# A change to a kernel

A Trainium2 kernel in raw Bass for eight cores. Each change is traced through the code before it is run; then its result is given, and at the end why.

## The inputs

From the reference program:

~~~python
kernel_name = 'mk_recurrent_d1_jaxref_1024_0d6967'
def setup_inputs(seed: int = 0):
    np.random.seed(seed)
    _w = jnp.asarray
    def _L0_attn_setup():
        import jax, jax.numpy as jnp
        import numpy as np
        import math
        D_MODEL = 1024
        N_HEADS = 16
        D_HEAD = D_MODEL // N_HEADS
        DECAY_MAX = 0.99
        LN_EPS = 1e-05
        def _decay_mask(S):
            i = jnp.arange(S, dtype=jnp.float32)[:, None]
            j = jnp.arange(S, dtype=jnp.float32)[None, :]
            diff = i - j
            return jnp.where(diff >= 0, jnp.power(jnp.float32(DECAY_MAX), diff), 0.0)
        key = jax.random.key(seed)
        ks = jax.random.split(key, 12)
        B, S = (2, 2048)
        x = jax.random.normal(ks[0], (B, S, D_MODEL), dtype=jnp.float32)
        def w(k):
            return jax.random.normal(k, (D_MODEL, D_MODEL), dtype=jnp.float32) * 0.02
        return {'x': x, 'Wq': w(ks[1]), 'bq': jnp.zeros((D_MODEL,), jnp.float32), 'Wk': w(ks[2]), 'bk': jnp.zeros((D_MODEL,), jnp.float32), 'Wv': w(ks[3]), 'bv': jnp.zeros((D_MODEL,), jnp.float32), 'Wg': w(ks[4]), 'bg': jnp.zeros((D_MODEL,), jnp.float32), 'Wo': w(ks[5]), 'bo': jnp.zeros((D_MODEL,), jnp.float32), 'gamma': jnp.ones((D_MODEL,), jnp.float32), 'beta': jnp.zeros((D_MODEL,), jnp.float32)}
    _L0_attn_in = _L0_attn_setup()
    def _L0_ffn_setup():
        import jax, jax.numpy as jnp
        import numpy as np
        N_EMBD = 1024
        N_STATE = 4096
        key = jax.random.key(seed)
        k_x, k_w1, k_b1, k_w2, k_b2 = jax.random.split(key, 5)
        x = jax.random.normal(k_x, (4, 2048, N_EMBD), dtype=jnp.float32)
        w1 = jax.random.normal(k_w1, (N_EMBD, N_STATE), dtype=jnp.float32) * (1.0 / np.sqrt(N_EMBD))
        b1 = jax.random.normal(k_b1, (N_STATE,), dtype=jnp.float32) * 0.02
        w2 = jax.random.normal(k_w2, (N_STATE, N_EMBD), dtype=jnp.float32) * (1.0 / np.sqrt(N_STATE))
        b2 = jax.random.normal(k_b2, (N_EMBD,), dtype=jnp.float32) * 0.02
        return {'x': x, 'w1': w1, 'b1': b1, 'w2': w2, 'b2': b2}
    _L0_ffn_in = _L0_ffn_setup()
    _d = {
        "L0_attn_x": _L0_attn_in["x"],
        "L0_attn_Wq": _L0_attn_in["Wq"],
        "L0_attn_bq": _L0_attn_in["bq"],
        "L0_attn_Wk": _L0_attn_in["Wk"],
        "L0_attn_bk": _L0_attn_in["bk"],
        "L0_attn_Wv": _L0_attn_in["Wv"],
        "L0_attn_bv": _L0_attn_in["bv"],
        "L0_attn_Wg": _L0_attn_in["Wg"],
        "L0_attn_bg": _L0_attn_in["bg"],
        "L0_attn_Wo": _L0_attn_in["Wo"],
        "L0_attn_bo": _L0_attn_in["bo"],
        "L0_attn_gamma": _L0_attn_in["gamma"],
        "L0_attn_beta": _L0_attn_in["beta"],
        "L0_ffn_w1": _L0_ffn_in["w1"],
        "L0_ffn_b1": _L0_ffn_in["b1"],
        "L0_ffn_w2": _L0_ffn_in["w2"],
        "L0_ffn_b2": _L0_ffn_in["b2"],
    }
    _x0 = _d["L0_attn_x"]
    _d["L0_attn_x"] = jax.random.normal(jax.random.fold_in(jax.random.key(seed), 1), (2, 8192, 1024), dtype=_x0.dtype)
    del _x0
    return _d
~~~

## The kernel

This version passes the check below. Parts that the changes do not touch are left out, as marked.

~~~python
import numpy as np
import ml_dtypes
from contextlib import ExitStack
import concourse.bass as bass
import concourse.mybir as mybir
from concourse.bass_utils import run_bass_kernel_spmd
F32 = mybir.dt.float32
BF16 = mybir.dt.bfloat16
I32 = mybir.dt.int32
AF = mybir.ActivationFunctionType
ALU = mybir.AluOpType
D = 0.99
SEG = 2048
PRE = 3072
CH = 128
NC = SEG // CH
NPT = PRE // 128
NPP = NPT // 2
DM = 1024
NDM = DM // 128
NH, DH = 16, 64
NP = NH // 2
DFF = 4096
NDH = DFF // 128
EPS = 1e-5
MAGIC = 0x5f3759df
D128 = float(D ** 128)
NGF = 4
C_SQ, C_SUM, C_KD, C_EPS, C_BQ, C_BK, C_B1, C_TRI, C_ID = 0, 26, 27, 28, 29, 37, 45, 77, 205
NCC = C_ID + 64
def build_nc():
    nc = bass.Bass("TRN2", target_bir_lowering=False, dynamic_dma_scratch_size=8192)
    xseg = nc.dram_tensor("xseg", [128, NC * DM], F32, kind="ExternalInput")
    xpre = nc.dram_tensor("xpre", [128, NPT * DM], F32, kind="ExternalInput")
    cst = nc.dram_tensor("cst", [128, NCC], F32, kind="ExternalInput")
    Wq = nc.dram_tensor("Wq", [128, NDM * DM], F32, kind="ExternalInput")
    Wk = nc.dram_tensor("Wk", [128, NDM * DM], F32, kind="ExternalInput")
    Wv = nc.dram_tensor("Wv", [128, NDM * DM], F32, kind="ExternalInput")
    Wg = nc.dram_tensor("Wg", [128, NDM * DM], F32, kind="ExternalInput")
    Wo = nc.dram_tensor("Wo", [128, NDM * DM], F32, kind="ExternalInput")
    w1 = nc.dram_tensor("w1", [128, NDH * DM], F32, kind="ExternalInput")
    w2 = nc.dram_tensor("w2", [128, NDH * DM], F32, kind="ExternalInput")
    bkv = nc.dram_tensor("bkv", [128, 2 * DM], F32, kind="ExternalInput")
    bgb = nc.dram_tensor("bgb", [128, 3 * DM], F32, kind="ExternalInput")
    bob = nc.dram_tensor("bob", [128, DM], F32, kind="ExternalInput")
    b2b = nc.dram_tensor("b2b", [128, DM], F32, kind="ExternalInput")
    out = nc.dram_tensor("out", [SEG, DM], F32, kind="ExternalOutput")
    s_scr = nc.dram_tensor("s_scr", [SEG, DM], F32, kind="Internal")
    w1b = nc.dram_tensor("w1b", [128, 24 * DM], BF16, kind="Internal")
    w2b = nc.dram_tensor("w2b", [128, NDH * DM], BF16, kind="Internal")
    st = ExitStack()
    def SB(name, shape, dtype):
        return st.enter_context(nc.sbuf_tensor(name, shape, dtype))
    def PS(name, n):
        return st.enter_context(nc.psum_tensor(name, [128, n], F32))
    def SEM(name):
        return st.enter_context(nc.semaphore(name))
    W3 = SB("W3", [128, 24576], BF16)
    WGO = SB("WGO", [128, 16384], BF16)
    W1A = SB("W1A", [128, 8192], BF16)
    xnT = SB("xnT", [128, 16384], BF16)
    AB = SB("AB", [128, 16384], BF16)
    HB = SB("HB", [128, 16384], BF16)
    EB = SB("EB", [128, 5120], F32)
    cS = SB("cS", [128, NCC], F32)
# ... lines 66 to 75 left out
    ident = cS[:, C_ID:C_ID + 64].bitcast(BF16)
    tri4 = cS[:, C_TRI:C_TRI + 128].unsqueeze(1).broadcast_to([128, 4, 128])
    def Wv_(dm, c0, n): return W3[:, 1024 * dm + c0:1024 * dm + c0 + n]
    def Wk_(dm, c0, n): return W3[:, 8192 + 1024 * dm + c0:8192 + 1024 * dm + c0 + n]
    def Wq_(dm, c0, n): return W3[:, 16384 + 1024 * dm + c0:16384 + 1024 * dm + c0 + n]
    def Wg_(dm, c0, n): return WGO[:, 1024 * dm + c0:1024 * dm + c0 + n]
    def Wo_(dm, c0, n): return WGO[:, 8192 + 1024 * dm + c0:8192 + 1024 * dm + c0 + n]
    def XH(j, c0, n):
        if j < 8:
            return W3[:, 16384 + 1024 * j + c0:16384 + 1024 * j + c0 + n]
        return WGO[:, 1024 * (j - 8) + c0:1024 * (j - 8) + c0 + n]
    def MS(at, c0, n): return W1A[:, 1024 * at + c0:1024 * at + c0 + n]
    def w1_(k, dm):
        if k < 8:
            return W1A[:, 1024 * k + 128 * dm:1024 * k + 128 * dm + 128]
        return W3[:, 1024 * (k - 8) + 128 * dm:1024 * (k - 8) + 128 * dm + 128]
    def w2_(lt, c0):
        if lt < 16:
            return WGO[:, 1024 * lt + c0:1024 * lt + c0 + 512]
        return AB[:, 1024 * (lt - 16) + c0:1024 * (lt - 16) + c0 + 512]
    def xnT_(dm, t0, n):
        return xnT[:, 2048 * dm + t0:2048 * dm + t0 + n]
    xnT3 = xnT[:, :].rearrange("p (d n) -> p d n", n=2048)
    MS3 = W1A[:, :].rearrange("p (b n) -> p b n", n=1024)
    Qb = [AB[:, 0:1024], AB[:, 1024:2048]]
    Kt = [AB[:, 2048:3072], AB[:, 3072:4096]]
    Kpad = AB[:, 4096:6144]
    Kp4 = Kpad.rearrange("p (h two n) -> p h two n", two=2, n=128)
    Vb = [AB[:, 6144:7168], AB[:, 7168:8192]]
    Pb = [AB[:, 8192:8704], AB[:, 8704:9216]]
    xnb = AB[:, 9216:10240]
    Gb = AB[:, 10240:12288].bitcast(F32)
    GG = AB[:, 14336:16384].bitcast(F32)
# ... lines 109 to 115 left out
    sstg = [EB[:, 1024:2048], AB[:, 12288:14336].bitcast(F32)]
    As = EB[:, 2048:2560].bitcast(BF16)
    AsT = EB[:, 2560:3072].bitcast(BF16)
    S = EB[:, 3072:3584]
    S3 = S.rearrange("p (h n) -> p h n", n=64)
    Sbd = EB[:, 3584:4096].bitcast(BF16)
    Sbd3 = Sbd.rearrange("p (h n) -> p h n", n=128)
    boS = EB[:, 4096:5120]
    xpb = ([HB[:, 4096:8192].bitcast(F32), HB[:, 0:4096].bitcast(F32)]
           + [AB[:, 4096 * k:4096 * k + 4096].bitcast(F32) for k in range(4)]
           + [EB[:, 0:2048], EB[:, 2048:4096]]
           + [xnT[:, 4096 * k:4096 * k + 4096].bitcast(F32) for k in range(4)])
    TP = [AB[:, 10240 + 1024 * k:11264 + 1024 * k] for k in range(6)] + [
# ... lines 129 to 136 left out
    ring = [PS("ring%d" % k, 512) for k in range(4)]
    psc = PS("psc", 1024)
    pR = PS("pR", 1024)
    ringb = [k[:, :].bitcast(BF16) for k in ring]
    bank = [ring[0][:, :], ring[1][:, :], ring[2][:, :], ring[3][:, :],
            psc[:, 0:512], psc[:, 512:1024], pR[:, 0:512], pR[:, 512:1024]]
    (U_K0, U_K1, U_G0, U_G1, U_V0, U_V1, U_Q0, U_AT, U_Q1, U_XT, U_KT, U_O0, U_O1) = range(13)
    def slot(i, u):
        return (13 * i + u) % 4
    def hslot(k):
        return (13 * NC + (k + 4 if k < 2 else k + 5 if k < 3 else k + 7 if k < 6
                           else k + 8 if k < 7 else k + 10)) % 4
    l_cst, l_bkv, l_bg, l_bo = SEM("consts_in"), SEM("bkv_in"), SEM("bgb_in"), SEM("bo_in")
    l_b2 = SEM("b2_in")
    l_xp = [SEM("xpre%d_in" % k) for k in range(NPP)]
    l_x0 = SEM("xpre_first_in")
    l_xs = [SEM("xseg0_in"), SEM("xseg1_in")]
    l_wv, l_wk, l_wq, l_wg, l_wo = (SEM("wv_in"), SEM("wk_in"), SEM("wq_in"), SEM("wg_in"),
                                    SEM("wo_in"))
    l_w1a, l_w1c, l_w2c = SEM("w1a_in"), SEM("w1_cast"), SEM("w2_cast")
    l_w1r, l_w2g, l_w2o, l_w2h = SEM("w1r_in"), SEM("w2g_in"), SEM("w2o_in"), SEM("w2h_in")
    l_ss = [SEM("s0_stored"), SEM("s1_stored")]
# ... lines 159 to 167 left out
    p_o = SEM("o_summed")
    p_sc, p_pv = SEM("scores_summed"), SEM("retained_summed")
    p_su = SEM("su_summed")
    p_kt, p_xt, p_at = SEM("k_transposed"), SEM("xn_transposed"), SEM("as_transposed")
# ... lines 172 to 178 left out
    d_zs, d_tp = SEM("z_ready"), SEM("tp_evicted")
    d_bk = SEM("bkd_ready")
    d_k, d_v, d_g = SEM("k_ready"), SEM("v_ready"), SEM("g_evicted")
    d_m = SEM("masked")
    d_su = SEM("state_ready")
    d_t, d_as = SEM("centred"), SEM("as_ready")
# ... lines 185 to 187 left out
    a_xn, a_xt, a_at = SEM("xn_ready"), SEM("xnT_ready"), SEM("asT_ready")
    a_q, a_kt, a_sb, a_sig, a_o = (SEM("q_ready"), SEM("kpad_ready"), SEM("sbd_ready"),
                                   SEM("sigmoid_ready"), SEM("o_evicted"))
    a_h, a_th = SEM("gelu_ready"), SEM("tanh_ready")
    g_ms, g_mb = SEM("zeroed"), SEM("mb_ready")
    g_gg, g_gb, g_s = SEM("gg_ready"), SEM("gb_ready"), SEM("s_ready")
    def sp_prog(e):
        def xpre_pair(pr):
            e.dma_start(out=xpb[pr], in_=xpre[:, 2048 * pr:2048 * pr + 2048]
                        ).then_inc(l_xp[pr], 16)
# ... lines 198 to 202 left out
        def x_chunk(c):
            e.dma_start(out=xg[c % 2], in_=xseg[:, 1024 * c:1024 * c + 1024]
                        ).then_inc(l_xs[c % 2], 16)
        e.wait_ge(a_xh, 2)
        x_chunk(0)
        x_chunk(1)
        e.wait_ge(a_xn, 1)
        x_chunk(2)
        for i in range(NC + 2):
            if i + 3 < NC:
                e.wait_ge(a_xn, i + 2)
                x_chunk(i + 3)
            if i == NC:
                e.wait_ge(p_q, 2 * NC)
                e.wait_ge(l_w1c, 16 * 6)
                e.dma_start(out=W3[:, :], in_=w1b[:, :]).then_inc(l_w1r, 16)
                e.wait_ge(p_g, 2 * NC)
                e.wait_ge(l_w2c, 16 * 8)
                e.dma_start(out=WGO[:, 0:8192], in_=w2b[:, 0:8192]).then_inc(l_w2g, 16)
            if i >= 2:
                o = i - 2
                e.wait_ge(g_s, o + 1)
                e.dma_start(out=s_scr[128 * o:128 * o + 128, :], in_=sstg[o % 2]).then_inc(l_ss[o % 2], 16)
        e.wait_ge(d_as, NC)
        e.wait_ge(p_pv, 4 * NC)
        e.wait_ge(l_ss[1], 8 * NC)
        e.dma_start(out=AB[:, :], in_=w2b[:, 16384:32768]).then_inc(l_w2h, 16)
        e.wait_ge(p_o, 2 * NC)
        e.dma_start(out=WGO[:, 8192:16384], in_=w2b[:, 8192:16384]).then_inc(l_w2o, 16)
        e.wait_ge(a_sb, 2 * NC)
        e.dma_start(out=b2S, in_=b2b[:, :]).then_inc(l_b2, 16)
        e.wait_ge(l_ss[0], 8 * NC)
        def again(q):
            n, c0 = q // 2, 512 * (q % 2)
            e.dma_start(out=xF[q % 2], in_=xseg[:, 1024 * n + c0:1024 * n + c0 + 512]
                        ).then_inc(l_x[q % 2], 16)
            e.dma_start(out=sF[q % 2], in_=s_scr[128 * n:128 * n + 128, c0:c0 + 512]
                        ).then_inc(l_s[q % 2], 16)
# ... lines 241 to 251 left out
    def pool_prog(e):
# ... lines 253 to 257 left out
        e.tensor_copy(mB.rearrange("p (d n) -> p d n", n=128),
                      mcol[:, :].unsqueeze(2).broadcast_to([128, NDM, 128])).then_inc(g_mb, 1)
        e.wait_ge(g_mb, 1)
        e.memset(Sbd, 0.0).then_inc(g_ms, 1)
        e.wait_ge(g_ms, 1)
        e.memset(Kp4[0:64, :, 1, :], 0.0).then_inc(g_ms, 1)
        e.wait_ge(g_ms, 2)
        e.memset(Kp4[64:128, :, 0, :], 0.0).then_inc(g_ms, 1)
        e.wait_ge(p_m, 7)
        e.dma_start(out=W3[:, 16384:24576], in_=Wq[:, :]).then_inc(l_wq, 16)
        e.dma_start(out=WGO[:, 0:8192], in_=Wg[:, :]).then_inc(l_wg, 16)
        e.dma_start(out=HB[:, 10240:16384].bitcast(F32), in_=bgb[:, :]).then_inc(l_bg, 16)
        e.dma_start(out=WGO[:, 8192:16384], in_=Wo[:, :]).then_inc(l_wo, 16)
        e.dma_start(out=boS, in_=bob[:, :]).then_inc(l_bo, 16)
        e.wait_ge(p_tp, 8)
        e.dma_start(out=W1A[:, :], in_=w1[:, 0:8192]).then_inc(l_w1a, 16)
        e.wait_ge(l_bg, 16)
        e.wait_ge(g_ms, 3)
        for i in range(1, NC + 2):
            a, o = i - 1, i - 2
            if a < NC:
# ... lines 279 to 284 left out
                e.tensor_tensor(GG, Gb, gmS, ALU.mult).then_inc(g_gg, 1)
                e.wait_ge(g_gg, a + 1)
                e.tensor_tensor(Gb, Gb, btS, ALU.mult).then_inc(g_gb, 1)
            if 1 <= i <= 6:
                k = i - 1
                e.dma_start(out=w1b[:, 4096 * k:4096 * k + 4096],
                            in_=w1[:, 8192 + 4096 * k:12288 + 4096 * k]).then_inc(l_w1c, 16)
            elif i <= 14:
                k = i - 7
                e.dma_start(out=w2b[:, 4096 * k:4096 * k + 4096],
                            in_=w2[:, 4096 * k:4096 * k + 4096]).then_inc(l_w2c, 16)
            if o >= 0:
# ... lines 297 to 301 left out
    BN = [1, 1, 2, 4, 4, 4, 4, 2, 2]
    B0 = [sum(BN[:b]) for b in range(len(BN))]
    def dve_prog(v):
        nch = [0]
        def step(ins):
            nch[0] += 1
            ins.then_inc(d_ch, 1)
        def after_step():
            v.wait_ge(d_ch, nch[0])
        def bn(src, k):
            step(v.bn_stats(bnst[:, 12 * k:12 * k + 6], src[:, 0:512]))
            step(v.bn_stats(bnst[:, 12 * k + 6:12 * k + 12], src[:, 512:1024]))
            after_step()
            step(v.bn_aggr(mv[:, 2 * k:2 * k + 2], bnst[:, 12 * k:12 * k + 12]))
        def var_of(k, n):
            return mv[:, 2 * k:2 * (k + n)].rearrange("p (t two) -> p t two", two=2)[:, :, 1:2]
        def mean_of(k, n):
            return mv[:, 2 * k:2 * (k + n)].rearrange("p (t two) -> p t two", two=2)[:, :, 0:1]
# ... lines 320 to 424 left out
        for ns in range(2):
# ... lines 426 to 445 left out
        for hh in range(2):
# ... lines 447 to 451 left out
        def K(c):
            for ns in range(2):
                v.wait_ge(p_k, 2 * c + ns + 1)
                if c == 0:
                    v.wait_ge(d_bk, 1)
                if c >= 2:
                    v.wait_ge(p_su, 2 * (c - 1))
                v.scalar_tensor_tensor(Kt[c % 2][:, 512 * ns:512 * ns + 512],
                                       ring[slot(c, U_K0 + ns)][:, :], cS[:, C_KD:C_KD + 1],
                                       bkd[:, 512 * ns:512 * ns + 512], ALU.mult, ALU.add
                                       ).then_inc(d_k, 1)
        def V(c, ns):
            v.wait_ge(p_v, 2 * c + ns + 1)
            if c >= 2:
                v.wait_ge(p_su, 2 * (c - 1))
            v.tensor_tensor(Vb[c % 2][:, 512 * ns:512 * ns + 512], ring[slot(c, U_V0 + ns)][:, :],
                            bvB[:, 512 * ns:512 * ns + 512], ALU.add).then_inc(d_v, 1)
        def G(c, ns):
            if ns == 0 and c >= 1:
                v.wait_ge(d_as, c)
            v.wait_ge(p_g, 2 * c + ns + 1)
            if c == 0:
                v.wait_ge(l_bg, 16)
            v.tensor_tensor(Gb[:, 512 * ns:512 * ns + 512], ring[slot(c + 1, U_G0 + ns)][:, :],
                            bgS[:, 512 * ns:512 * ns + 512], ALU.add).then_inc(d_g, 1)
        def mask(a, b):
            v.wait_ge(p_sc, 4 * a + b + 1)
            if 4 * a + b >= 2:
                v.wait_ge(p_pv, 4 * a + b - 1)
            v.tensor_tensor(Pb[b % 2].rearrange("p (h n) -> p h n", n=128),
                            psc[:, 512 * (b % 2):512 * (b % 2) + 512].rearrange(
                                "p (h n) -> p h n", n=128),
                            tri4, ALU.mult).then_inc(d_m, 1)
        def r_stats(a, ns):
            v.wait_ge(p_pv, 4 * a + 2 * ns + 2)
            step(v.bn_stats(bnst[:, 108 + 6 * ns:114 + 6 * ns], pR[:, 512 * ns:512 * ns + 512]))
        def x_stats(c):
            v.wait_ge(l_xs[c % 2], 16 * (c // 2 + 1))
            bn(xg[c % 2], 8)
            after_step()
            step(v.tensor_scalar(vE[:, 8:9], mv[:, 17:18], EPS, None, ALU.add))
        def x_scale(c):
            cs = slice(NPT + c, NPT + c + 1)
            step(v.tensor_copy(scA[:, cs], nY[:, 8:9]))
            v.scalar_tensor_tensor(biA[:, cs], mv[:, 16:17], -1.0, nY[:, 8:9],
                                   ALU.mult, ALU.mult).then_inc(d_ln, 1)
        def r_scale(k):
            after_step()
            step(v.bn_aggr(mv[:, 18:20], bnst[:, 108:120]))
            after_step()
            step(v.tensor_tensor(vE[:, 9:10], mv[:, 19:20], cS[:, C_EPS:C_EPS + 1], ALU.add))
            rsqrt(slice(k, 10))
        def state(a):
            for hh in range(2):
                r0 = 64 * hh
                v.wait_ge(p_su, 2 * a + 2)
                v.wait_ge(a_sb, 2 * a + 2)
                v.scalar_tensor_tensor(S3[r0:r0 + 64], S3[r0:r0 + 64], D128,
                                       psc3[r0:r0 + 64, :, r0:r0 + 64], ALU.mult, ALU.add
                                       ).then_inc(d_su, 1)
        def late(a):
            v.wait_ge(g_gg, a + 1)
            v.scalar_tensor_tensor(tS, pR[:, :], mv[:, 18:19], GG, ALU.subtract, ALU.mult
                                   ).then_inc(d_t, 1)
            v.wait_ge(d_t, a + 1)
            v.wait_ge(g_gb, a + 1)
            if a >= 1:
                v.wait_ge(p_at, a)
            v.scalar_tensor_tensor(As, tS, nY[:, 9:10], Gb, ALU.mult, ALU.add
                                   ).then_inc(d_as, 1)
        K(0)
        v.wait_ge(p_s0, 1)
        after_step()
        for hh in range(2):
# ... lines 526 to 575 left out
    def act_prog(a):
        def xnorm(c):
            a.wait_ge(d_ln, c + 1)
            if c >= 1:
                a.wait_ge(p_xt, c)
            a.activation(xnb, xg[c % 2], AF.Identity, bias=biA[:, NPT + c:NPT + c + 1],
                         scale=scA[:, NPT + c:NPT + c + 1]).then_inc(a_xn, 1)
        def xT(c):
            a.wait_ge(p_xt, c + 1)
            a.copy(xnT3[:, :, 128 * c:128 * c + 128],
                   ringb[slot(c - 1, U_XT)].rearrange("p (d n) -> p d n", n=128)
                   ).then_inc(a_xt, 1)
        def Q(c, half):
            a.wait_ge(p_q, 2 * c + half + 1)
            if c >= 2:
                a.wait_ge(p_pv, 4 * (c - 1))
            for f in range(4 * half, 4 * half + 4):
                k = a.activation(Qb[c % 2][:, 128 * f:128 * f + 128],
                                 ring[slot(c, [U_Q0, U_Q1][half])]
                                 [:, 128 * (f % 4):128 * (f % 4) + 128],
                                 AF.Identity, bias=cS[:, C_BQ + f:C_BQ + f + 1])
            k.then_inc(a_q, 1)
        def KT(c):
            a.wait_ge(p_kt, c + 1)
            if c == 0:
                a.wait_ge(g_ms, 3)
            else:
                a.wait_ge(p_sc, 4 * c)
            src = ringb[slot(c, U_KT)].rearrange("p (h n) -> p h n", n=128)
            a.copy(Kp4[0:64, :, 0, :], src[0:64]).then_inc(a_kt, 1)
            a.copy(Kp4[64:128, :, 1, :], src[64:128]).then_inc(a_kt, 1)
        def sbd(c):
            a.wait_ge(d_su, 2 * c + 2)
            if c == 0:
                a.wait_ge(g_ms, 1)
            else:
                a.wait_ge(p_pv, 4 * c)
            for hh in range(2):
                r0 = 64 * hh
                a.activation(Sbd3[r0:r0 + 64, :, r0:r0 + 64], S3[r0:r0 + 64], AF.Copy,
                             scale=D128).then_inc(a_sb, 1)
        def sig(c):
            for ns in range(2):
                a.wait_ge(d_g, 2 * c + ns + 1)
                g = Gb[:, 512 * ns:512 * ns + 512]
                a.activation(g, g, AF.Sigmoid).then_inc(a_sig, 1)
        def asT(o, k):
            a.wait_ge(p_at, o + 1)
            if o >= 1:
                a.wait_ge(p_o, 2 * o)
            a.copy(AsT, ringb[k]).then_inc(a_at, 1)
        def O(o, ns, k):
            a.wait_ge(p_o, 2 * o + ns + 1)
            if o >= 2 and ns == 0:
                a.wait_ge(l_ss[o % 2], 16 * (o // 2))
            a.copy(sstg[o % 2][:, 512 * ns:512 * ns + 512], ring[k][:, :]).then_inc(a_o, 1)
        def gelu(g, lt):
            k = 32 * g + lt
            a.wait_ge(p_h, k + 1)
            if lt == 0 and g >= 1:
                a.wait_ge(p_y, 8 * g)
            if k == 8:
                a.wait_ge(d_g, 2 * NC)
                a.wait_ge(g_gb, NC)
            a.activation(HB[:, 512 * lt:512 * lt + 512], ring[hslot(k)][:, :], AF.Gelu,
                         bias=cS[:, C_B1 + lt:C_B1 + lt + 1]).then_inc(a_h, 1)
# ... lines 642 to 676 left out
               bank[3].bitcast(BF16)[:, 384:640].rearrange("p (b n) -> p b n", n=128))
        a.copy(MS(7, 768, 128), bank[3].bitcast(BF16)[:, 640:768]).then_inc(a_pe, 1)
        xnorm(0)
        xT(0)
        xnorm(1)
        Q(0, 0)
        Q(0, 1)
        xT(1)
        KT(0)
        sbd(0)
        for i in range(1, NC):
            o = i - 2
            if i + 1 < NC:
                xnorm(i + 1)
            sig(i - 1)
            Q(i, 0)
            if o >= 0:
                asT(o, slot(i, U_AT))
            Q(i, 1)
            if i + 1 < NC:
                xT(i + 1)
            KT(i)
            if o >= 0:
                O(o, 0, slot(i, U_O0))
                O(o, 1, slot(i, U_O1))
# ... lines 702 to 728 left out
    def pe_prog(t):
        def mm(o, l, r, start, stop):
            return t.matmul(o, l, r, start=start, stop=stop, skip_group_check=True)
# ... lines 732 to 752 left out
        def turn(at, bk, k0):
            for k, bt in enumerate(range(at + 1, NDM)):
                i = t.transpose(bank[bk].bitcast(BF16)[:, 128 * (k0 + k):128 * (k0 + k) + 128],
                                MS(at, 128 * bt, 128), ident)
            i.then_inc(p_tr, 1)
# ... lines 758 to 778 left out
        for ns in range(2):
            for at in range(NDM):
                i = mm(bank[ns], mB[:, 128 * at:128 * at + 128], Wv_(at, 512 * ns, 512),
                       at == 0, at == NDM - 1)
            i.then_inc(p_z, 1)
        def xT(c):
            t.wait_ge(a_xn, c + 1)
            if c == 0:
                t.wait_ge(d_zs, 2)
            else:
                t.wait_ge(d_v, 2 * c)
            k = ringb[slot(c - 1, U_XT)]
            for dm in range(NDM):
                i = t.transpose(k[:, 128 * dm:128 * dm + 128], xnb[:, 128 * dm:128 * dm + 128],
                                ident)
            i.then_inc(p_xt, 1)
        for n in range(NDM):
            at = 7 - n
# ... lines 797 to 808 left out
                           bt == 0, bt == NDM - 1)
            i.then_inc(p_tp, 1)
            if n == 4:
                xT(0)
        def K(c):
            t.wait_ge(a_xt, c + 1)
            for ns in range(2):
                if c == 0:
                    t.wait_ge(l_wk, 16)
                elif ns == 1:
                    t.wait_ge(a_kt, 2 * c)
                for dm in range(NDM):
                    i = mm(ring[slot(c, U_K0 + ns)][:, :], xnT_(dm, 128 * c, 128),
                           Wk_(dm, 512 * ns, 512), dm == 0, dm == NDM - 1)
                i.then_inc(p_k, 1)
        def V(c, ns):
            t.wait_ge(d_k, 2 * c + ns + 1)
            for dm in range(NDM):
                i = mm(ring[slot(c, U_V0 + ns)][:, :], xnT_(dm, 128 * c, 128),
                       Wv_(dm, 512 * ns, 512), dm == 0, dm == NDM - 1)
            i.then_inc(p_v, 1)
        def Q(c, half):
            if c == 0:
                t.wait_ge(l_wq, 16)
            if half == 1:
                t.wait_ge(d_v, 2 * c + 1)
            elif c >= 1:
                t.wait_ge(d_g, 2 * c - 1)
            for f in range(4 * half, 4 * half + 4):
                for dm in range(NDM):
                    i = mm(ring[slot(c, [U_Q0, U_Q1][half])]
                           [:, 128 * (f % 4):128 * (f % 4) + 128],
                           Wq_(dm, 128 * f, 128), xnT_(dm, 128 * c, 128), dm == 0, dm == NDM - 1)
            i.then_inc(p_q, 1)
        def G(c, ns):
            for dm in range(NDM):
                i = mm(ring[slot(c + 1, U_G0 + ns)][:, :], xnT_(dm, 128 * c, 128),
                       Wg_(dm, 512 * ns, 512), dm == 0, dm == NDM - 1)
            i.then_inc(p_g, 1)
        def KT(c):
            t.wait_ge(d_k, 2 * c + 2)
            t.wait_ge(a_q, 2 * c + 1)
            k = ringb[slot(c, U_KT)]
            for hp in range(NP):
                i = t.transpose(k[:, 128 * hp:128 * hp + 128],
                                Kt[c % 2][:, 128 * hp:128 * hp + 128], ident)
            i.then_inc(p_kt, 1)
        def scores(a, b):
            if b == 0:
                t.wait_ge(a_q, 2 * a + 2)
                t.wait_ge(a_kt, 2 * a + 2)
                t.wait_ge(d_su, 2 * a + 2)
            elif b >= 2:
                t.wait_ge(d_m, 4 * a + b - 1)
            for h in range(4 * b, 4 * b + 4):
                c0 = 512 * (b % 2) + 128 * (h % 4)
                i = mm(psc[:, c0:c0 + 128], Kpad[:, 128 * h:128 * h + 128],
                       Qb[a % 2][:, 128 * (h // 2):128 * (h // 2) + 128], True, True)
            i.then_inc(p_sc, 1)
        def retained(a, b):
            if b == 0:
                t.wait_ge(a_sb, 2 * a + 2)
                t.wait_ge(d_v, 2 * a + 2)
                if a >= 1:
                    t.wait_ge(d_t, a)
            for hp in (2 * b, 2 * b + 1):
                mm(pR[:, 128 * hp:128 * hp + 128], Qb[a % 2][:, 128 * hp:128 * hp + 128],
                   Sbd[:, 128 * hp:128 * hp + 128], hp % 4 == 0, False)
            t.wait_ge(d_m, 4 * a + b + 1)
            for h in range(4 * b, 4 * b + 4):
                i = mm(pR[:, 64 * h:64 * h + 64], Pb[b % 2][:, 128 * (h % 4):128 * (h % 4) + 128],
                       Vb[a % 2][:, 64 * h:64 * h + 64], False, True)
            i.then_inc(p_pv, 1)
        def su(a):
            t.wait_ge(d_m, 4 * a + 4)
            for hp in range(NP):
                i = mm(psc[:, 128 * hp:128 * hp + 128], Kt[a % 2][:, 128 * hp:128 * hp + 128],
                       Vb[a % 2][:, 128 * hp:128 * hp + 128], True, True)
                if hp % 4 == 3:
                    i.then_inc(p_su, 1)
        def asT(o, k):
            t.wait_ge(d_as, o + 1)
            for dm in range(NDM):
                i = t.transpose(ringb[k][:, 128 * dm:128 * dm + 128],
                                As[:, 128 * dm:128 * dm + 128], ident)
            i.then_inc(p_at, 1)
        def O(o, ns, k):
            t.wait_ge(a_at, o + 1)
            if o == 0:
                t.wait_ge(l_wo, 16)
            for dm in range(NDM):
                i = mm(ring[k][:, :], AsT[:, 128 * dm:128 * dm + 128], Wo_(dm, 512 * ns, 512),
                       dm == 0, dm == NDM - 1)
            i.then_inc(p_o, 1)
# ... lines 903 to 905 left out
        for hp in range(NP):
# ... lines 907 to 909 left out
        i.then_inc(p_s0, 1)
        V(0, 0)
        V(0, 1)
        Q(0, 0)
        Q(0, 1)
        xT(1)
        KT(0)
        t.wait_ge(l_wg, 16)
        for i in range(1, NC):
            a, o = i - 1, i - 2
            K(i)
            scores(a, 0)
            if i >= 3:
                t.wait_ge(a_o, 2 * (i - 3) + 1)
            elif i == 2:
                t.wait_ge(d_g, 2)
            G(a, 0)
            scores(a, 1)
            if i >= 3:
                t.wait_ge(a_o, 2 * (i - 3) + 2)
            else:
                t.wait_ge(a_q, 2 * i)
            G(a, 1)
            V(i, 0)
            retained(a, 0)
# ... lines 935 to 937 left out
            scores(a, 3)
            Q(i, 0)
            retained(a, 2)
            if o >= 0:
                t.wait_ge(d_g, 2 * i)
                asT(o, slot(i, U_AT))
            Q(i, 1)
            retained(a, 3)
            if i + 1 < NC:
                xT(i + 1)
            KT(i)
            su(a)
            if o >= 0:
                O(o, 0, slot(i, U_O0))
                t.wait_ge(a_q, 2 * i + 2)
                O(o, 1, slot(i, U_O1))
        def H(g, lt):
            for dm in range(NDM):
                i = mm(ring[hslot(32 * g + lt)][:, :], w1_(lt, dm), xnT_(dm, 512 * g, 512),
                       dm == 0, dm == NDM - 1)
            i.then_inc(p_h, 1)
# ... lines 959 to 965 left out
        retained(a, 0)
        scores(a, 2)
        t.wait_ge(l_w1a, 16)
        t.wait_ge(d_v, 2 * NC)
        H(0, 0)
        retained(a, 1)
        scores(a, 3)
        t.wait_ge(a_kt, 2 * NC)
        H(0, 1)
        retained(a, 2)
        t.wait_ge(d_g, 2 * NC)
# ... lines 977 to 980 left out
        O(NC - 2, 0, slot(NC, 8))
        t.wait_ge(a_h, 2)
        O(NC - 2, 1, slot(NC, 9))
        t.wait_ge(a_at, NC - 1)
        H(0, 3)
        t.wait_ge(a_h, 3)
        H(0, 4)
# ... lines 988 to 994 left out
        O(NC - 1, 0, slot(NC, 15))
        t.wait_ge(a_h, 6)
        O(NC - 1, 1, slot(NC, 16))
        t.wait_ge(a_at, NC)
        H(0, 7)
        t.wait_ge(l_w1r, 16)
        t.wait_ge(a_h, 7)
# ... lines 1002 to 1039 left out
def _pm(a, nt, n):
    return np.ascontiguousarray(
        np.asarray(a, np.float32).reshape(nt, 128, n)
        .transpose(1, 0, 2).reshape(128, nt * n))
def _host_consts():
    j = np.arange(128, dtype=np.float64)
    kd = D ** (128 - j)
    tri = (np.arange(128)[None, :] >= np.arange(128)[:, None]).astype(np.float32)
    ident = np.eye(128, dtype=ml_dtypes.bfloat16).view(np.float32)
    return kd[:, None], EPS * 64.0 * kd[:, None] ** 2, tri, ident
def shared_inputs(inputs):
    f32 = np.float32
    def rows(*vs):
        v = np.concatenate([np.asarray(v, f32).reshape(-1) for v in vs])
        return np.ascontiguousarray(np.broadcast_to(v[None, :], (128, v.size)))
    w1 = np.asarray(inputs["L0_ffn_w1"], f32).reshape(NDM, 128, NDH, 128)
# ... lines 1056 to 1061 left out
        w1=np.ascontiguousarray(w1.transpose(1, 2, 0, 3).reshape(128, NDH * DM)),
# ... lines 1063 to 1080 left out
    kd, eps, tri, ident = _host_consts()
    def colT(v, nt):
        return np.asarray(v, f32).reshape(nt, 128).T
# ... lines 1084 to 1089 left out
    m.update(xseg=_pm(xseg, NC, DM), xpre=_pm(xpre, NPT, DM),
             cst=np.ascontiguousarray(cst, dtype=f32))
    return m
def kernel(**inputs):
    shared = shared_inputs(inputs)
    in_maps = [core_inputs(inputs, core, shared) for core in range(8)]
    nc = build_nc()
    res = run_bass_kernel_spmd(nc, in_maps, core_ids=list(range(8)))
    shards = [res.results[i]["out"] for i in range(8)]
    full = np.concatenate(shards, axis=0).reshape(2, 8192, 1024)
    return np.ascontiguousarray(full.astype(np.float32))
# ... lines 1101 to 1117 left out
~~~

## The check

Each version is built for the chip and then run in the instruction-level simulator with its race detector on. The run must end, and the outputs must be finite and agree with the reference within bounds. A version can fail by a data race, a semaphore race, a deadlock, NaN or inf, wrong values, a read of memory that it has not written, or a refusal by the build. The simulator fills memory that was never written with NaN and refuses most reads of bytes that still belong to an earlier tile.

## Change 1, to the kernel above

~~~diff
--- before.py
+++ after.py
@@ -97,10 +97,10 @@
         return xnT[:, 2048 * dm + t0:2048 * dm + t0 + n]
     xnT3 = xnT[:, :].rearrange("p (d n) -> p d n", n=2048)
     MS3 = W1A[:, :].rearrange("p (b n) -> p b n", n=1024)
-    Qb = [AB[:, 0:1024], AB[:, 1024:2048]]
+    Qp = [HB[:, 0:2048], AB[:, 0:2048]]
+    Qp4 = [k.rearrange("p (h two n) -> p h two n", two=2, n=128) for k in Qp]
     Kt = [AB[:, 2048:3072], AB[:, 3072:4096]]
-    Kpad = AB[:, 4096:6144]
-    Kp4 = Kpad.rearrange("p (h two n) -> p h two n", two=2, n=128)
+    KT_ = [AB[:, 4096:5120], AB[:, 5120:6144]]
     Vb = [AB[:, 6144:7168], AB[:, 7168:8192]]
     Pb = [AB[:, 8192:8704], AB[:, 8704:9216]]
     xnb = AB[:, 9216:10240]
@@ -118,8 +118,7 @@
     AsT = EB[:, 2560:3072].bitcast(BF16)
     S = EB[:, 3072:3584]
     S3 = S.rearrange("p (h n) -> p h n", n=64)
-    Sbd = EB[:, 3584:4096].bitcast(BF16)
-    Sbd3 = Sbd.rearrange("p (h n) -> p h n", n=128)
+    Sb = EB[:, 3584:3840].bitcast(BF16)
     boS = EB[:, 4096:5120]
     xpb = ([HB[:, 4096:8192].bitcast(F32), HB[:, 0:4096].bitcast(F32)]
            + [AB[:, 4096 * k:4096 * k + 4096].bitcast(F32) for k in range(4)]
@@ -140,16 +139,19 @@
     ringb = [k[:, :].bitcast(BF16) for k in ring]
     bank = [ring[0][:, :], ring[1][:, :], ring[2][:, :], ring[3][:, :],
             psc[:, 0:512], psc[:, 512:1024], pR[:, 0:512], pR[:, 512:1024]]
-    (U_K0, U_K1, U_G0, U_G1, U_V0, U_V1, U_Q0, U_AT, U_Q1, U_XT, U_KT, U_O0, U_O1) = range(13)
+    (U_K0, U_K1, U_G0, U_G1, U_V0, U_V1, U_Q0, U_Q1, U_O0, U_O1) = range(10)
     def slot(i, u):
-        return (13 * i + u) % 4
+        return (10 * i + u) % 4
     def hslot(k):
-        return (13 * NC + (k + 4 if k < 2 else k + 5 if k < 3 else k + 7 if k < 6
+        return (10 * NC + (k + 4 if k < 2 else k + 5 if k < 3 else k + 7 if k < 6
                            else k + 8 if k < 7 else k + 10)) % 4
     l_cst, l_bkv, l_bg, l_bo = SEM("consts_in"), SEM("bkv_in"), SEM("bgb_in"), SEM("bo_in")
     l_b2 = SEM("b2_in")
     l_xp = [SEM("xpre%d_in" % k) for k in range(NPP)]
     l_x0 = SEM("xpre_first_in")
+    l_xt = SEM("xnT_turned")
+    l_kt = [SEM("kT0_turned"), SEM("kT1_turned")]
+    l_at = SEM("asT_turned")
     l_xs = [SEM("xseg0_in"), SEM("xseg1_in")]
     l_wv, l_wk, l_wq, l_wg, l_wo = (SEM("wv_in"), SEM("wk_in"), SEM("wq_in"), SEM("wg_in"),
                                     SEM("wo_in"))
@@ -208,7 +210,18 @@
         x_chunk(1)
         e.wait_ge(a_xn, 1)
         x_chunk(2)
-        for i in range(NC + 2):
+        for i in range(NC + 3):
+            if 2 <= i <= NC - 1:
+                o = i - 2
+                e.wait_ge(d_as, o + 1)
+                e.wait_ge(p_o, 2 * o)
+                e.dma_start(out=AsT.rearrange("p (d n) -> p d n", n=128), in_=As, transpose=True
+                            ).then_inc(l_at, 16)
+                if i + 1 < NC:
+                    c = i + 1
+                    e.wait_ge(a_xn, c + 1)
+                    e.dma_start(out=xnT3[:, :, 128 * c:128 * c + 128], in_=xnb, transpose=True
+                                ).then_inc(l_xt, 16)
             if i + 3 < NC:
                 e.wait_ge(a_xn, i + 2)
                 x_chunk(i + 3)
@@ -216,20 +229,27 @@
                 e.wait_ge(p_q, 2 * NC)
                 e.wait_ge(l_w1c, 16 * 6)
                 e.dma_start(out=W3[:, :], in_=w1b[:, :]).then_inc(l_w1r, 16)
+            if i >= 3:
+                o = i - 3
+                e.wait_ge(g_s, o + 1)
+                e.dma_start(out=s_scr[128 * o:128 * o + 128, :], in_=sstg[o % 2]
+                            ).then_inc(l_ss[o % 2], 16)
+            if 2 <= i <= NC - 1:
+                e.wait_ge(d_k, 2 * i + 2)
+                e.wait_ge(p_sc, 4 * (i - 1))
+                e.dma_start(out=KT_[i % 2].rearrange("p (d n) -> p d n", n=128), in_=Kt[i % 2],
+                            transpose=True).then_inc(l_kt[i % 2], 16)
+            if i == NC:
                 e.wait_ge(p_g, 2 * NC)
                 e.wait_ge(l_w2c, 16 * 8)
                 e.dma_start(out=WGO[:, 0:8192], in_=w2b[:, 0:8192]).then_inc(l_w2g, 16)
-            if i >= 2:
-                o = i - 2
-                e.wait_ge(g_s, o + 1)
-                e.dma_start(out=s_scr[128 * o:128 * o + 128, :], in_=sstg[o % 2]).then_inc(l_ss[o % 2], 16)
         e.wait_ge(d_as, NC)
         e.wait_ge(p_pv, 4 * NC)
         e.wait_ge(l_ss[1], 8 * NC)
         e.dma_start(out=AB[:, :], in_=w2b[:, 16384:32768]).then_inc(l_w2h, 16)
         e.wait_ge(p_o, 2 * NC)
         e.dma_start(out=WGO[:, 8192:16384], in_=w2b[:, 8192:16384]).then_inc(l_w2o, 16)
-        e.wait_ge(a_sb, 2 * NC)
+        e.wait_ge(a_sb, NC)
         e.dma_start(out=b2S, in_=b2b[:, :]).then_inc(l_b2, 16)
         e.wait_ge(l_ss[0], 8 * NC)
         def again(q):
@@ -258,11 +278,12 @@
         e.tensor_copy(mB.rearrange("p (d n) -> p d n", n=128),
                       mcol[:, :].unsqueeze(2).broadcast_to([128, NDM, 128])).then_inc(g_mb, 1)
         e.wait_ge(g_mb, 1)
-        e.memset(Sbd, 0.0).then_inc(g_ms, 1)
-        e.wait_ge(g_ms, 1)
-        e.memset(Kp4[0:64, :, 1, :], 0.0).then_inc(g_ms, 1)
-        e.wait_ge(g_ms, 2)
-        e.memset(Kp4[64:128, :, 0, :], 0.0).then_inc(g_ms, 1)
+        for k in range(2):
+            if k == 1:
+                e.wait_ge(g_ms, 2)
+            e.memset(Qp4[k][0:64, :, 1, :], 0.0).then_inc(g_ms, 1)
+            e.wait_ge(g_ms, 2 * k + 1)
+            e.memset(Qp4[k][64:128, :, 0, :], 0.0).then_inc(g_ms, 1)
         e.wait_ge(p_m, 7)
         e.dma_start(out=W3[:, 16384:24576], in_=Wq[:, :]).then_inc(l_wq, 16)
         e.dma_start(out=WGO[:, 0:8192], in_=Wg[:, :]).then_inc(l_wg, 16)
@@ -270,9 +291,8 @@
         e.dma_start(out=WGO[:, 8192:16384], in_=Wo[:, :]).then_inc(l_wo, 16)
         e.dma_start(out=boS, in_=bob[:, :]).then_inc(l_bo, 16)
         e.wait_ge(p_tp, 8)
-        e.dma_start(out=W1A[:, :], in_=w1[:, 0:8192]).then_inc(l_w1a, 16)
         e.wait_ge(l_bg, 16)
-        e.wait_ge(g_ms, 3)
+        e.wait_ge(g_ms, 4)
         for i in range(1, NC + 2):
             a, o = i - 1, i - 2
             if a < NC:
@@ -285,12 +305,14 @@
                 e.tensor_tensor(GG, Gb, gmS, ALU.mult).then_inc(g_gg, 1)
                 e.wait_ge(g_gg, a + 1)
                 e.tensor_tensor(Gb, Gb, btS, ALU.mult).then_inc(g_gb, 1)
-            if 1 <= i <= 6:
-                k = i - 1
+            if i == 2:
+                e.dma_start(out=W1A[:, :], in_=w1[:, 0:8192]).then_inc(l_w1a, 16)
+            elif 3 <= i <= 8:
+                k = i - 3
                 e.dma_start(out=w1b[:, 4096 * k:4096 * k + 4096],
                             in_=w1[:, 8192 + 4096 * k:12288 + 4096 * k]).then_inc(l_w1c, 16)
-            elif i <= 14:
-                k = i - 7
+            if 8 <= i <= 15:
+                k = i - 8
                 e.dma_start(out=w2b[:, 4096 * k:4096 * k + 4096],
                             in_=w2[:, 4096 * k:4096 * k + 4096]).then_inc(l_w2c, 16)
             if o >= 0:
@@ -505,7 +527,7 @@
             for hh in range(2):
                 r0 = 64 * hh
                 v.wait_ge(p_su, 2 * a + 2)
-                v.wait_ge(a_sb, 2 * a + 2)
+                v.wait_ge(a_sb, a + 1)
                 v.scalar_tensor_tensor(S3[r0:r0 + 64], S3[r0:r0 + 64], D128,
                                        psc3[r0:r0 + 64, :, r0:r0 + 64], ALU.mult, ALU.add
                                        ).then_inc(d_su, 1)
@@ -515,8 +537,10 @@
                                    ).then_inc(d_t, 1)
             v.wait_ge(d_t, a + 1)
             v.wait_ge(g_gb, a + 1)
-            if a >= 1:
-                v.wait_ge(p_at, a)
+            if a == NC - 1:
+                v.wait_ge(p_at, 1)
+            elif a >= 1:
+                v.wait_ge(l_at, 16 * a)
             v.scalar_tensor_tensor(As, tS, nY[:, 9:10], Gb, ALU.mult, ALU.add
                                    ).then_inc(d_as, 1)
         K(0)
@@ -576,53 +600,46 @@
     def act_prog(a):
         def xnorm(c):
             a.wait_ge(d_ln, c + 1)
-            if c >= 1:
+            if c >= 4:
+                a.wait_ge(l_xt, 16 * (c - 3))
+            elif c >= 1:
                 a.wait_ge(p_xt, c)
             a.activation(xnb, xg[c % 2], AF.Identity, bias=biA[:, NPT + c:NPT + c + 1],
                          scale=scA[:, NPT + c:NPT + c + 1]).then_inc(a_xn, 1)
-        def xT(c):
+        def xT(c, k):
             a.wait_ge(p_xt, c + 1)
             a.copy(xnT3[:, :, 128 * c:128 * c + 128],
-                   ringb[slot(c - 1, U_XT)].rearrange("p (d n) -> p d n", n=128)
-                   ).then_inc(a_xt, 1)
+                   ringb[k].rearrange("p (d n) -> p d n", n=128)).then_inc(a_xt, 1)
         def Q(c, half):
+            if c == 0 and half == 0:
+                a.wait_ge(g_ms, 4)
             a.wait_ge(p_q, 2 * c + half + 1)
             if c >= 2:
                 a.wait_ge(p_pv, 4 * (c - 1))
             for f in range(4 * half, 4 * half + 4):
-                k = a.activation(Qb[c % 2][:, 128 * f:128 * f + 128],
-                                 ring[slot(c, [U_Q0, U_Q1][half])]
-                                 [:, 128 * (f % 4):128 * (f % 4) + 128],
-                                 AF.Identity, bias=cS[:, C_BQ + f:C_BQ + f + 1])
+                for hh in range(2):
+                    r0 = 64 * hh
+                    k = a.activation(Qp4[c % 2][r0:r0 + 64, f, hh, :],
+                                     ring[slot(c, U_Q0 + half)]
+                                     [r0:r0 + 64, 128 * (f % 4):128 * (f % 4) + 128],
+                                     AF.Identity, bias=cS[r0:r0 + 64, C_BQ + f:C_BQ + f + 1])
             k.then_inc(a_q, 1)
         def KT(c):
             a.wait_ge(p_kt, c + 1)
-            if c == 0:
-                a.wait_ge(g_ms, 3)
-            else:
-                a.wait_ge(p_sc, 4 * c)
-            src = ringb[slot(c, U_KT)].rearrange("p (h n) -> p h n", n=128)
-            a.copy(Kp4[0:64, :, 0, :], src[0:64]).then_inc(a_kt, 1)
-            a.copy(Kp4[64:128, :, 1, :], src[64:128]).then_inc(a_kt, 1)
+            a.copy(KT_[c % 2], ringb[slot(c, U_O1)]).then_inc(a_kt, 1)
         def sbd(c):
             a.wait_ge(d_su, 2 * c + 2)
-            if c == 0:
-                a.wait_ge(g_ms, 1)
-            else:
+            if c >= 1:
                 a.wait_ge(p_pv, 4 * c)
-            for hh in range(2):
-                r0 = 64 * hh
-                a.activation(Sbd3[r0:r0 + 64, :, r0:r0 + 64], S3[r0:r0 + 64], AF.Copy,
-                             scale=D128).then_inc(a_sb, 1)
+            a.activation(Sb, S, AF.Copy, scale=D128).then_inc(a_sb, 1)
         def sig(c):
             for ns in range(2):
                 a.wait_ge(d_g, 2 * c + ns + 1)
                 g = Gb[:, 512 * ns:512 * ns + 512]
                 a.activation(g, g, AF.Sigmoid).then_inc(a_sig, 1)
         def asT(o, k):
-            a.wait_ge(p_at, o + 1)
-            if o >= 1:
-                a.wait_ge(p_o, 2 * o)
+            a.wait_ge(p_at, o - NC + 3)
+            a.wait_ge(p_o, 2 * o)
             a.copy(AsT, ringb[k]).then_inc(a_at, 1)
         def O(o, ns, k):
             a.wait_ge(p_o, 2 * o + ns + 1)
@@ -677,11 +694,11 @@
                bank[3].bitcast(BF16)[:, 384:640].rearrange("p (b n) -> p b n", n=128))
         a.copy(MS(7, 768, 128), bank[3].bitcast(BF16)[:, 640:768]).then_inc(a_pe, 1)
         xnorm(0)
-        xT(0)
+        xT(0, 0)
         xnorm(1)
+        xT(1, slot(0, U_O0))
         Q(0, 0)
         Q(0, 1)
-        xT(1)
         KT(0)
         sbd(0)
         for i in range(1, NC):
@@ -689,13 +706,12 @@
             if i + 1 < NC:
                 xnorm(i + 1)
             sig(i - 1)
+            if i == 1:
+                xT(2, slot(1, U_O0))
             Q(i, 0)
-            if o >= 0:
-                asT(o, slot(i, U_AT))
             Q(i, 1)
-            if i + 1 < NC:
-                xT(i + 1)
-            KT(i)
+            if i == 1:
+                KT(1)
             if o >= 0:
                 O(o, 0, slot(i, U_O0))
                 O(o, 1, slot(i, U_O1))
@@ -781,16 +797,11 @@
                 i = mm(bank[ns], mB[:, 128 * at:128 * at + 128], Wv_(at, 512 * ns, 512),
                        at == 0, at == NDM - 1)
             i.then_inc(p_z, 1)
-        def xT(c):
+        def xT(c, k):
             t.wait_ge(a_xn, c + 1)
-            if c == 0:
-                t.wait_ge(d_zs, 2)
-            else:
-                t.wait_ge(d_v, 2 * c)
-            k = ringb[slot(c - 1, U_XT)]
             for dm in range(NDM):
-                i = t.transpose(k[:, 128 * dm:128 * dm + 128], xnb[:, 128 * dm:128 * dm + 128],
-                                ident)
+                i = t.transpose(ringb[k][:, 128 * dm:128 * dm + 128],
+                                xnb[:, 128 * dm:128 * dm + 128], ident)
             i.then_inc(p_xt, 1)
         for n in range(NDM):
             at = 7 - n
@@ -809,14 +820,18 @@
                            bt == 0, bt == NDM - 1)
             i.then_inc(p_tp, 1)
             if n == 4:
-                xT(0)
+                t.wait_ge(d_zs, 1)
+                xT(0, 0)
         def K(c):
-            t.wait_ge(a_xt, c + 1)
+            if c <= 2:
+                t.wait_ge(a_xt, c + 1)
+            else:
+                t.wait_ge(l_xt, 16 * (c - 2))
             for ns in range(2):
                 if c == 0:
                     t.wait_ge(l_wk, 16)
-                elif ns == 1:
-                    t.wait_ge(a_kt, 2 * c)
+                else:
+                    t.wait_ge(a_q, 2 * c - 1 + ns)
                 for dm in range(NDM):
                     i = mm(ring[slot(c, U_K0 + ns)][:, :], xnT_(dm, 128 * c, 128),
                            Wk_(dm, 512 * ns, 512), dm == 0, dm == NDM - 1)
@@ -830,13 +845,11 @@
         def Q(c, half):
             if c == 0:
                 t.wait_ge(l_wq, 16)
-            if half == 1:
-                t.wait_ge(d_v, 2 * c + 1)
-            elif c >= 1:
-                t.wait_ge(d_g, 2 * c - 1)
+            else:
+                t.wait_ge(d_g, 2 * c - 1 + half)
             for f in range(4 * half, 4 * half + 4):
                 for dm in range(NDM):
-                    i = mm(ring[slot(c, [U_Q0, U_Q1][half])]
+                    i = mm(ring[slot(c, U_Q0 + half)]
                            [:, 128 * (f % 4):128 * (f % 4) + 128],
                            Wq_(dm, 128 * f, 128), xnT_(dm, 128 * c, 128), dm == 0, dm == NDM - 1)
             i.then_inc(p_q, 1)
@@ -847,33 +860,35 @@
             i.then_inc(p_g, 1)
         def KT(c):
             t.wait_ge(d_k, 2 * c + 2)
-            t.wait_ge(a_q, 2 * c + 1)
-            k = ringb[slot(c, U_KT)]
+            t.wait_ge(d_v, 2 * c + 2)
             for hp in range(NP):
-                i = t.transpose(k[:, 128 * hp:128 * hp + 128],
+                i = t.transpose(ringb[slot(c, U_O1)][:, 128 * hp:128 * hp + 128],
                                 Kt[c % 2][:, 128 * hp:128 * hp + 128], ident)
             i.then_inc(p_kt, 1)
         def scores(a, b):
             if b == 0:
                 t.wait_ge(a_q, 2 * a + 2)
-                t.wait_ge(a_kt, 2 * a + 2)
+                if a < 2:
+                    t.wait_ge(a_kt, a + 1)
+                else:
+                    t.wait_ge(l_kt[a % 2], 16 * (a // 2))
                 t.wait_ge(d_su, 2 * a + 2)
             elif b >= 2:
                 t.wait_ge(d_m, 4 * a + b - 1)
-            for h in range(4 * b, 4 * b + 4):
-                c0 = 512 * (b % 2) + 128 * (h % 4)
-                i = mm(psc[:, c0:c0 + 128], Kpad[:, 128 * h:128 * h + 128],
-                       Qb[a % 2][:, 128 * (h // 2):128 * (h // 2) + 128], True, True)
+            for hp in (2 * b, 2 * b + 1):
+                c0 = 512 * (b % 2) + 256 * (hp % 2)
+                i = mm(psc[:, c0:c0 + 256], KT_[a % 2][:, 128 * hp:128 * hp + 128],
+                       Qp[a % 2][:, 256 * hp:256 * hp + 256], True, True)
             i.then_inc(p_sc, 1)
         def retained(a, b):
             if b == 0:
-                t.wait_ge(a_sb, 2 * a + 2)
+                t.wait_ge(a_sb, a + 1)
                 t.wait_ge(d_v, 2 * a + 2)
                 if a >= 1:
                     t.wait_ge(d_t, a)
-            for hp in (2 * b, 2 * b + 1):
-                mm(pR[:, 128 * hp:128 * hp + 128], Qb[a % 2][:, 128 * hp:128 * hp + 128],
-                   Sbd[:, 128 * hp:128 * hp + 128], hp % 4 == 0, False)
+            for h in range(4 * b, 4 * b + 4):
+                mm(pR[:, 64 * h:64 * h + 64], Qp[a % 2][:, 128 * h:128 * h + 128],
+                   Sb[:, 64 * (h // 2):64 * (h // 2) + 64], h % 8 == 0, False)
             t.wait_ge(d_m, 4 * a + b + 1)
             for h in range(4 * b, 4 * b + 4):
                 i = mm(pR[:, 64 * h:64 * h + 64], Pb[b % 2][:, 128 * (h % 4):128 * (h % 4) + 128],
@@ -893,7 +908,10 @@
                                 As[:, 128 * dm:128 * dm + 128], ident)
             i.then_inc(p_at, 1)
         def O(o, ns, k):
-            t.wait_ge(a_at, o + 1)
+            if o >= NC - 2:
+                t.wait_ge(a_at, o - NC + 3)
+            else:
+                t.wait_ge(l_at, 16 * (o + 1))
             if o == 0:
                 t.wait_ge(l_wo, 16)
             for dm in range(NDM):
@@ -910,9 +928,10 @@
         i.then_inc(p_s0, 1)
         V(0, 0)
         V(0, 1)
+        t.wait_ge(d_v, 1)
+        xT(1, slot(0, U_O0))
         Q(0, 0)
         Q(0, 1)
-        xT(1)
         KT(0)
         t.wait_ge(l_wg, 16)
         for i in range(1, NC):
@@ -921,14 +940,14 @@
             scores(a, 0)
             if i >= 3:
                 t.wait_ge(a_o, 2 * (i - 3) + 1)
-            elif i == 2:
-                t.wait_ge(d_g, 2)
+            else:
+                t.wait_ge(a_xt, i + 1)
             G(a, 0)
             scores(a, 1)
             if i >= 3:
                 t.wait_ge(a_o, 2 * (i - 3) + 2)
             else:
-                t.wait_ge(a_q, 2 * i)
+                t.wait_ge(a_kt, i)
             G(a, 1)
             V(i, 0)
             retained(a, 0)
@@ -938,18 +957,16 @@
             scores(a, 3)
             Q(i, 0)
             retained(a, 2)
-            if o >= 0:
-                t.wait_ge(d_g, 2 * i)
-                asT(o, slot(i, U_AT))
             Q(i, 1)
             retained(a, 3)
-            if i + 1 < NC:
-                xT(i + 1)
-            KT(i)
             su(a)
-            if o >= 0:
+            t.wait_ge(d_v, 2 * i + 1)
+            if i == 1:
+                xT(2, slot(1, U_O0))
+                KT(1)
+            else:
                 O(o, 0, slot(i, U_O0))
-                t.wait_ge(a_q, 2 * i + 2)
+                t.wait_ge(d_v, 2 * i + 2)
                 O(o, 1, slot(i, U_O1))
         def H(g, lt):
             for dm in range(NDM):
@@ -966,11 +983,11 @@
         retained(a, 0)
         scores(a, 2)
         t.wait_ge(l_w1a, 16)
-        t.wait_ge(d_v, 2 * NC)
+        t.wait_ge(a_q, 2 * NC - 1)
         H(0, 0)
         retained(a, 1)
         scores(a, 3)
-        t.wait_ge(a_kt, 2 * NC)
+        t.wait_ge(a_q, 2 * NC)
         H(0, 1)
         retained(a, 2)
         t.wait_ge(d_g, 2 * NC)
@@ -981,7 +998,7 @@
         O(NC - 2, 0, slot(NC, 8))
         t.wait_ge(a_h, 2)
         O(NC - 2, 1, slot(NC, 9))
-        t.wait_ge(a_at, NC - 1)
+        t.wait_ge(a_at, 1)
         H(0, 3)
         t.wait_ge(a_h, 3)
         H(0, 4)
@@ -995,7 +1012,7 @@
         O(NC - 1, 0, slot(NC, 15))
         t.wait_ge(a_h, 6)
         O(NC - 1, 1, slot(NC, 16))
-        t.wait_ge(a_at, NC)
+        t.wait_ge(a_at, 2)
         H(0, 7)
         t.wait_ge(l_w1r, 16)
         t.wait_ge(a_h, 7)
~~~

### Trace

1. The diff in order.
- `Qp` (HB 0:2048, AB 0:2048) replaces `Qb`; `KT_` replaces `Kpad`.
- `Sb` (512 bf16) replaces `Sbd`.
- Ring units go from 13 to 10; `l_xt`, `l_kt`, `l_at` are new.
- SP gains transposing DMAs for AsT, xnT and KT_; its stores move one trip later.
- Pool zeroes `Qp`; the w1/w2 DMAs move.
- DVE: `a_sb` counts and the wait in `late` change.
- ACT: xnorm, xT, Q, KT, sbd, asT change.
- PE: xT, K, Q, KT, scores, retained, O and ring waits change; the tail waits change.

2. Ring slots. Is each bank drained before its next writer? With 10i ≡ 2i mod 4, trip i uses K at 2i, 2i+1; G at 2i+2, 2i+3; V at 2i, 2i+1; Q at 2i+2, 2i+3; O at 2i, 2i+1. V waits `d_k` 2c+ns+1, Q waits `d_g` 2c-1+half, O waits `d_v` 2i+1 and 2i+2. K(i+1) lands on Q(i) and waits `a_q, 2 * c - 1 + ns`, which is 2i+1 then 2i+2. G lands on O(i-3), slot 2(i-1) ≡ 2i+2, and waits `a_o` 2(i-3)+1, +2. Every middle trip matches.

3. First trips. K(0) 0,1; V(0) 0,1; xT(1) in slot(0,8)=0 after `d_v` 1; Q(0) in 2,3; KT(0) in slot 1 after `d_v` 2. K(1) in 2,3 waits a_q 1,2. G(0) in 0,1 waits a_xt 2 and a_kt 1. V(1) in 2,3; Q(1) in 0,1; xT(2) in 18%4=2 after d_v 3; KT(1) in 3 after d_v 4. K(2) in 0,1. G(1) in 2,3 waits a_xt 3, a_kt 2. All closed.

Q(0,1) now opens bank 3 early. The printed ACT copies from bank[3] precede xnorm(0), and PE's xT(1) waits a_xn 2 before Q, so those are ordered. The users in left-out lines cannot be checked.

4. `xT(0, 0)` waits d_zs 1, not 2. Bank 0 holds the ns=0 half of z, so one drain should suffice if d_zs counts per half; the DVE loop is left out. Bank 1 is next written by K(0) ns=1, whose own waits are a_xt 1 and l_wk. Whether TP or S0 waits in left-out lines order DVE's second z read is unseen, so a residual doubt stays here.

5. Tail. 10*16 and 13*16 are both 0 mod 4, so slot(NC,u) and hslot keep their numbers. Trip 15 ends O(13) in 158%4=2 and 3, the same as 206%4 and 207%4 before. H(0,0) in slot 0 follows Q(15,0): `a_q, 2 * NC - 1` is 31. H(0,1) in slot 1 follows Q(15,1): 32. Both hold.

6. KT_ transfers. SP trip i waits d_k 2i+2 and p_sc 4(i-1), so Kt[i%2] is written and scores(i-2) have left KT_[i%2]. scores(2) wait l_kt[0] 16; scores(15) wait l_kt[1] 16*7, and odd i in 3..15 give seven. Could DVE overwrite Kt while the DMA reads it? K(c) waits p_su 2(c-1); su(c-2) follows scores(c-2) on PE, which waited for that transfer.

7. AsT. Trips 2..15 move o=0..13. late(a) waits 16a: late(14) needs 224, fourteen transfers. late(15) waits p_at 1, which is PE's asT(14). O(13) waits 224; O(14), O(15) wait a_at 1 and 2. ACT asT(14) waits p_at 1 and p_o 28, so O(13) has read AsT. SP waits p_o 2o before each overwrite. One transfer is in flight per semaphore: the next needs d_as, and late waited l_at first. No other increment can meet those waits.

8. xnT. Trip i moves c=i+1, first c=3, after a_xn c+1. xnorm(4) waits l_xt 16, xnorm(15) waits 192, before overwriting xnb. K(3) waits 16, K(15) waits 208; trips 2..14 give thirteen. Counts agree.

9. Can SP's in-order waits make a cycle? At trip i: d_as i-1 (late(i-2), whose retained runs in PE trip i-1), p_o 2(i-2) (O(i-3), PE trip i-1), a_xn i+2 (ACT start of trip i), g_s i-2 (O(i-3)), then d_k 2i+2 (K(i)). K(i) needs l_xt from SP trip i-1; scores(i-1) need l_kt from SP trip i-1; O(i-2) needs l_at from SP trip i. DVE G(i-1) already waits d_as i-1, so late precedes it. All arrows go backwards. ACT trip 1 takes xT(2) before Q(1,0); PE reaches xT(2) after Q(1,1) without needing a_q, so no loop there.

10. Stores. O(o) runs in trip o+2 and waits for store o-2, issued in SP trip o+1. O(15) waits for store 13 at i=16, behind p_q and l_w1c, whose six DMAs end at Pool trip 8. i=16..18 store 13, 14, 15. w2 has eight pieces, i=8..15; l_w1a is issued at i=2 and waited in the tail. No cycle appears.

11. Transpose legality. The Trainium skill's DMA page requires HWDGE, an SBUF destination, a 2-byte dtype and partitions a multiple of 16; all three are SP, bf16, 128 by 1024, into SBUF. All come from SP, one stream, so the two-stream corruption does not apply. The 3-D output means out[p,d,n]=in[n,128d+p], matching the PE transposes. Acceptance of that shape by the builder is not shown.

12. Values. Qp column 128h holds head h on its own 64 rows and zeros elsewhere. scores use KT_ block hp with 256 moving columns, giving heads 2hp, 2hp+1 at 256*(hp%2): the order mask and Pb expect. retained multiplies Qp[128h] by Sb[64(h//2)], rows of the other head nulled by zeros. `h % 8 == 0` opens each pR bank once; by the Trainium skill's PSUM page later first writes into cleared columns overwrite, then Pb products add. Sound.

13. Zeros and Qp[0]. Pool increments g_ms to 4; ACT waits 4 before Q(0,0), and Q only writes head rows. Q(c) waits p_pv 4(c-1), so retained(c-2) is finished. gelu lt 0..3 overwrites HB 0:2048 after H(0,0), itself after retained(14), Qp[0]'s last reader.

HB 0:2048 was xpb[1]; whether xg, mB or bkv occupies it sits in left-out lines. bgb takes 10240:16384, and two xg buffers plus 4096 columns of biases could still leave 2048 free, so no conflict is shown.

14. Sb. a_sb rises once per chunk; state, retained and SP use a+1 and NC. sbd waits p_pv 4c before overwriting. W1A's DMA still follows p_tp 8.

15. Weighing. No printed line yields a fault. The riskiest new access is Kt read by DMA while DVE recycles it, closed by scores' l_kt wait through p_su. The remaining risks are the unseen HB map, d_zs 1, and the transpose form. The forecast is a pass.

Verdict before the run: it passes the check (chance of passing: 71 in 100).

### Result

The version passed the check. It also gave the right result on a Trainium2 chip.

## Why change 1 passed

A near version failed with a semaphore race:

~~~text
SemaphoreRace: SP (I-9613) increments semaphore 119:kT_turned from 16 to 32 and is not ordered after PE (I-1392)'s wait for it >= 16, which can be met by SP (I-9601) (incremented it to 16) and also by this update: on hardware the wait may pass after either.
~~~

From that version to this one:

~~~diff
--- before.py
+++ after.py
@@ -151,5 +151,5 @@
     l_x0 = SEM("xpre_first_in")
     l_xt = SEM("xnT_turned")
-    l_kt = SEM("kT_turned")
+    l_kt = [SEM("kT0_turned"), SEM("kT1_turned")]
     l_at = SEM("asT_turned")
     l_xs = [SEM("xseg0_in"), SEM("xseg1_in")]
@@ -239,5 +239,5 @@
                 e.wait_ge(p_sc, 4 * (i - 1))
                 e.dma_start(out=KT_[i % 2].rearrange("p (d n) -> p d n", n=128), in_=Kt[i % 2],
-                            transpose=True).then_inc(l_kt, 16)
+                            transpose=True).then_inc(l_kt[i % 2], 16)
             if i == NC:
                 e.wait_ge(p_g, 2 * NC)
@@ -872,5 +872,5 @@
                     t.wait_ge(a_kt, a + 1)
                 else:
-                    t.wait_ge(l_kt, 16 * (a - 1))
+                    t.wait_ge(l_kt[a % 2], 16 * (a // 2))
                 t.wait_ge(d_su, 2 * a + 2)
             elif b >= 2:
~~~

The near version broke on the counting of the KT_ transfers, and the repair changes only that. In the near version one `l_kt` served every chunk and `scores(a, 0)` waited for `16 * (a - 1)`. Right before transfer 3, SP waits for `d_k` 8 and `p_sc` 8; its earlier waits in that trip (`d_as` 2, `p_o` 2, `a_xn` 5, `g_s` 1) do not cover `scores(2, 0)` either. PE issues K(3) before `scores(2, 0)`, and `p_sc` 8 covers scores(0) and scores(1) only, so SP could raise 16 to 32 before PE had passed its wait for 16. That is the message's pattern, and its values fix the pair: in the near version only `scores(2, 0)` waits for 16, and the second transfer, chunk 3, is the one that raises the count from 16 to 32.

With `l_kt[i % 2]`, transfer 3 counts on the other semaphore. The next increment on `l_kt[0]` is transfer 4, which waits `p_sc` 12. PE completes scores(2) only after its wait for 16, so that increment is ordered. In general, from c = 4 on, transfer c waits `p_sc` 4(c-1), which covers scores(c-2), the previous waiter on the same parity; transfers 2 and 3 are the first on their semaphores and have no earlier waiter.

The rule behind the message: an increment must be ordered after a wait that it could also meet, or after the increments that this wait counted. The Trainium skill's DMA page agrees, asking for one semaphore per in-flight slot because two DMAs sharing one can fill the count with partial completions. The near version on a chip: not run.

The trace in hindsight. Step 6 came closest: it names `p_sc` 4(i-1), the parity counts and scores' `l_kt` wait, but uses them only for the buffers Kt and KT_. It never asks whether a later increment can meet an earlier wait; only step 7 asks that, for `l_at`. Step 8 counts `l_xt` rightly, yet leaves untested whether transfer c+1 follows PE's wait in K(c) or the increments that this wait counts; the second holds in the printed code, since transfer c+1 waits `a_xn` c+2 and xnorm(c+1) waits `l_xt` 16(c-2), the count that K(c) waits for. Step 4's `d_zs` 1, step 11's transpose form and step 13's HB map rested on unseen lines or the builder; the build, the clean check and the correct chip result leave no fault shown there.

To carry over. When a change adds DMAs that count on a semaphore over a double buffer, check that each later increment is issued only after the earlier wait has passed, or after the increments which that wait counted. If two transfers can be in flight, as KT_ 2 and 3 can here, give each slot its own semaphore.
